# A change to a kernel

A Trainium2 kernel in raw Bass. Each change is traced through the code before it is run; then its result is given, and at the end why.

## The inputs

From the reference program:

~~~python
kernel_name = 'mk_lm_tower_d1_tok_ids512_r4_d8cc5d'
~~~

The reference program's inputs, by name, type and shape:

~~~text
x: int32 [32, 256]
L0_tok_emb_table: float32 [125, 128]
L0_tok_conv_w: float32 [128, 4, 2]
L0_attn_Wq: float32 [128, 128]
L0_attn_Wk: float32 [128, 128]
L0_attn_Wv: float32 [128, 128]
L0_attn_rel_pos_bias: float32 [1, 8, 127]
L0_ffn_gate_weight: float32 [16, 128]
L0_ffn_w1: float32 [16, 512, 128]
L0_ffn_w2: float32 [16, 128, 512]
~~~

## The kernel

This version passes the check below. Parts that the changes do not touch are left out, as marked.

~~~python
from contextlib import ExitStack
import concourse.bass as bass
from concourse import mybir
F32 = mybir.dt.float32
BF16 = mybir.dt.bfloat16
I32 = mybir.dt.int32
U32 = mybir.dt.uint32
ALU = mybir.AluOpType
ACT = mybir.ActivationFunctionType
AX = mybir.AxisListType
P = 128
BATCH, T, D = 32, 256, 128
NT = T // P
TILES = BATCH * NT
H, HD = 8, 16
VW = 32
VOCAB, CONTEXT, GROUP = 125, 2, 4
WINDOW = 64
NREL = 2 * WINDOW - 1
BIASW = NT * P + P
E, F = 16, 512
TOP_K = 2
CAP = BATCH * T + P
ZERO_ROW = E * CAP
BLOCKS = -(-(BATCH * T * TOP_K // P + E - 1) // 8) * 8
ZERO_PARTS = 16
UNROLL = 8
AHEAD = 2
EPS = 1e-5
TURNS = BLOCKS // UNROLL
assert TURNS - 2 == E
LOW = -3.0e38
TERMS = [(0, 0), (0, 1), (1, 0), (1, 1), (0, 2), (2, 0)]
KROWS = len(TERMS) * HD
POOL_CONSTANTS, DVE_CONSTANTS = 23, 16
IDENT_MADE, GROUPS_MADE = 7, 9
FIRST_STEP, LAST_STEP = -5, BATCH + 2
BIAS_STEP = -2
LOOP_FROM, LOOP_TO = 4, 24
def settled(eng, passed, b):
    if not isinstance(b.n, int):
        eng.sem_inc(passed, 1)
class Batch:
    def __init__(self, quad, off, in_loop):
        self.n = off + 4 * quad
        self.par = off % 2
        self.quarter = off % 4
        self.half = off // 2 + 2 * quad
        self.live = in_loop or 0 <= off < BATCH
def run_steps(eng, step):
    for s in range(FIRST_STEP, LOOP_FROM):
        step(lambda d: Batch(0, s + d, False))
    with eng.Fori(LOOP_FROM // 4, LOOP_TO // 4) as quad:
        for u in range(4):
            step(lambda d: Batch(quad, u + d, True))
    for s in range(LOOP_TO, LAST_STEP + 1):
        step(lambda d: Batch(0, s + d, False))
def run_turns(eng, turn):
    turn(0)
    with eng.Fori(1, TURNS - 1) as i:
        turn(i)
    turn(TURNS - 1)
def wait(eng, semaphore, count):
    if not isinstance(count, int) or count > 0:
        eng.wait_ge(semaphore, count)
def tower_kernel(nc, x, emb, conv_w, wq, wk, wv, rel_bias, gate_w, w1, w2, out):
    with ExitStack() as ctx:
        def sb(name, shape, dt=F32):
            return ctx.enter_context(nc.sbuf_tensor(name, shape, dt))
        def pb(name, shape=(P, 512), dt=F32):
            return ctx.enter_context(nc.psum_tensor(name, list(shape), dt))
        def sem(name):
            return ctx.enter_context(nc.semaphore(name))
        expert_rows = nc.dram_tensor("expert_rows", (ZERO_ROW + P, D), F32)
        bias_rows = nc.dram_tensor("bias_rows", (H, 512), F32)
# ... lines 76 to 80 left out
        earlier = sb("earlier", [P, P], BF16)
# ... lines 82 to 146 left out
        before = [sb(f"before{i}", [P, NT, E], BF16) for i in range(2)]
# ... lines 148 to 187 left out
        bank_a, bank_b, bank_c = pb("bank_a"), pb("bank_b"), pb("bank_c")
# ... lines 189 to 207 left out
        S = {n: sem(n) for n in names}
# ... lines 209 to 212 left out
        stacked = [sem(f"stacked{i}") for i in range(2)]
        STAT, LN2, RSTD2, ROUTE, COUNT, SLOT = 4, 4, 2, 8, 2, 4
        SP, PE, DVE = mybir.EngineType.SP, mybir.EngineType.PE, mybir.EngineType.DVE
        def plan_values(engine, at, largest_value):
            values = []
            for half in range(UNROLL // 4):
                _, four = nc.values_load_multi_w_load_instructions(
                    plan_i[0:1, bass.ds(at + 4 * half, 4)], engines=[engine], min_val=0, max_val=largest_value,
                    skip_runtime_bounds_check_because="the plan is made on the chip from counts and cut to this range")
                values += list(four)
            return values
        def zero_ends(eng, engine, half):
            for quad in range(2):
                first = E // 2 * half + 4 * quad
                _, ends = nc.values_load_multi_w_load_instructions(
                    end_i[0:1, first:first + 4], engines=[engine], min_val=0, max_val=ZERO_ROW - P,
                    skip_runtime_bounds_check_because="a region's start and a count of at most every token")
                for end in ends:
                    eng.dma_start(expert_rows[bass.ds(end, P), :], zeros[:, :]).then_inc(S["padded"], 16)
        def zero_sums(eng, first, last):
            eng.wait_ge(S["turned_mm"], H * BATCH)
            for i in range(first, last):
                part = sums[:, i * (E * F // ZERO_PARTS):(i + 1) * (E * F // ZERO_PARTS)]
                if eng is nc.vector:
                    ins = eng.memset(part, 0.0)
                else:
                    ins = eng.copy(part.rearrange("p (a b) -> p a b", b=P),
                                   zeros[:, :].unsqueeze(1).broadcast_to([P, E * F // ZERO_PARTS // P, P]))
                ins.then_inc(S["sums_zero"], 1)
        def route_logits(v, b):
            if b.live:
                v.wait_ge(S["logit_mm"], b.n + 1)
                v.tensor_copy(logits[:, :, :].rearrange("p t e -> p (t e)"), logit_ps).then_inc(S["route_dve"], 1)
        def route_largest(v, b):
            if b.live:
                v.wait_ge(S["route_dve"], ROUTE * b.n + 1)
                settled(v, S["vector_passed"], b)
                for t in range(NT):
                    v.max(largest[:, t, :], logits[:, t, :]).then_inc(S["route_dve"], 1)
        def route_index(v, b):
            if b.live:
                v.wait_ge(S["route_dve"], ROUTE * b.n + 1 + NT)
                settled(v, S["vector_passed"], b)
                for t in range(NT):
                    v.max_index(largest_at[:, t, :], largest[:, t, :], logits[:, t, :]).then_inc(S["route_dve"], 1)
        def route_choice(v, b):
            if b.live:
                v.wait_ge(S["route_dve"], ROUTE * b.n + 1 + 2 * NT)
                wait(v, S["chosen_kept"], b.n - 1)
                wait(v, S["slot_dve"], SLOT * b.n - SLOT)
                for k in range(TOP_K):
                    at = largest_at[:, :, k:k + 1].broadcast_to([P, NT, E])
                    ex = expert_f[:, :].unsqueeze(1).broadcast_to([P, NT, E])
                    v.tensor_tensor(chosen[b.par][:, k, :, :], ex, at, ALU.is_equal).then_inc(S["route_dve"], 1)
                v.tensor_tensor(gap_all[:, bass.ds(NT * b.n, NT)].unsqueeze(2), largest[:, :, 1:2],
                                largest[:, :, 0:1], ALU.subtract).then_inc(S["gap_done"], 1)
        def route_mask(v, b):
            if b.live:
                v.wait_ge(S["route_dve"], ROUTE * b.n + 1 + 2 * NT + TOP_K)
                v.wait_ge(S["gap_done"], b.n + 1)
                wait(v, S["rank_mm"], b.n - 1)
                wait(v, S["count_dve"], COUNT * b.n - COUNT)
                v.tensor_tensor(mask[b.par][:, :, :], chosen[b.par][:, 0, :, :], chosen[b.par][:, 1, :, :],
                                ALU.add).then_inc(S["route_dve"], 1)
        def route_count(v, b, tile):
            if b.live:
                cur, nxt, m = before[b.par], before[1 - b.par], mask[b.par]
                if tile == 0:
                    v.wait_ge(S["route_dve"], ROUTE * b.n + ROUTE)
                    wait(v, S["count_dve"], COUNT * b.n)
                    v.tensor_tensor(cur[:, 1, :], cur[:, 0, :], m[:, 0, :], ALU.add).then_inc(S["count_dve"], 1)
                else:
                    v.wait_ge(S["count_dve"], COUNT * b.n + 1)
                    wait(v, S["rank_mm"], b.n)
                    v.tensor_tensor(nxt[:, 0, :], cur[:, 1, :], m[:, 1, :], ALU.add).then_inc(S["count_dve"], 1)
        def place(v, b, stage):
            if not b.live:
                return
            if stage == 0:
                v.wait_ge(S["rank_mm"], b.n + 1)
                wait(v, S["slot_dve"], SLOT * b.n)
                v.tensor_tensor(slot[:, :, :], rank_ps.rearrange("p (t e) -> p t e", e=E),
                                region[:, :].unsqueeze(1).broadcast_to([P, NT, E]), ALU.add).then_inc(
                    S["slot_dve"], 1)
            if stage == 1:
                v.wait_ge(S["slot_dve"], SLOT * b.n + 1)
                v.tensor_tensor(slot_of[:, :, :, :], chosen[b.par][:, :, :, :],
                                slot[:, :, :].unsqueeze(1).broadcast_to([P, TOP_K, NT, E]), ALU.mult).then_inc(
                    S["slot_dve"], 1)
            if stage == 2:
                v.wait_ge(S["slot_dve"], SLOT * b.n + 2)
                v.tensor_reduce(slot_f[:, :], slot_of[:, :, :, :].rearrange("p k t e -> p (k t) e"), AX.X,
                                ALU.add).then_inc(S["slot_dve"], 1)
            if stage == 3:
                v.wait_ge(S["slot_dve"], SLOT * b.n + 3)
                wait(v, scattered[b.par], 16 * TOP_K * NT * b.half)
                v.tensor_copy(slot_i[b.par][:, :], slot_f[:, :]).then_inc(S["slot_dve"], 1)
        def finish_sync(sp):
            sp.wait_ge(S["plan_done"], 1)
# ... lines 312 to 314 left out
            for i in range(2):
                sp.wait_ge(scattered[i], 16 * TOP_K * TILES // 2)
            sp.wait_ge(S["val_mm"], 2 * BATCH)
            sp.wait_ge(S["plan_done"], 2)
            def load(turn):
                if not isinstance(turn, int):
                    sp.wait_ge(S["gates_done"], 1)
                    sp.dma_start(w2_nat[:, bass.ds(turn + -1, 1), :],
                                 w2[bass.ds(turn + -1, 1), :, :].rearrange("e d f -> d e f")).then_inc(S["w2_in"], 16)
                rows = plan_values(SP, UNROLL * turn, ZERO_ROW)
                for u, row in enumerate(rows):
                    wait(sp, S["block_turned"], UNROLL * turn + u - UNROLL + 1)
                    sp.dma_start(block_rows[u], expert_rows[bass.ds(row, P), :]).then_inc(block_in[u], 16)
# ... lines 328 to 333 left out
        def finish_scalar(act):
            act.wait_ge(S["gap_done"], BATCH)
            act.activation(gap_exp[:, :], gap_all[:, :], ACT.Exp).then_inc(S["gap_exp_done"], 1)
            act.wait_ge(S["plan_done"], 1)
            zero_ends(act, mybir.EngineType.Activation, 1)
            def copy_rows(k, u):
                act.wait_ge(S["block_turned"], k + 1)
                act.copy(blockT[u % 4], turn_ps[u % 4]).then_inc(S["blockT_done"], 1)
            def silu(k, u):
                act.wait_ge(S["up_mm"], k + 1)
                wait(act, S["summed"], k - 1)
                act.activation(hidden[u % 2], up_ps[u % 4][:, :], ACT.Silu).then_inc(S["silu_done"], 1)
            for u in range(AHEAD):
                copy_rows(u, u)
            def turn_of_blocks(turn):
                for u in range(UNROLL):
                    if not isinstance(turn, int) or turn < TURNS - 1 or u < UNROLL - AHEAD:
                        copy_rows(UNROLL * turn + u + AHEAD, u + AHEAD)
                    silu(UNROLL * turn + u, u)
# ... lines 353 to 357 left out
        def finish_vector(v):
            done = 0
            def link(ins):
                nonlocal done
                done += 1
                ins.then_inc(S["plan_dve"], 1)
                v.wait_ge(S["plan_dve"], done)
# ... lines 365 to 388 left out
            v.wait_ge(S["gap_exp_done"], 1)
            v.wait_ge(S["chosen_kept"], BATCH)
            v.wait_ge(S["val_mm"], 2 * BATCH)
            link(v.tensor_scalar(gap_exp1[:, :], gap_exp[:, :], 1.0, None, ALU.add))
            link(v.reciprocal(share[:, 0, :], gap_exp1[:, :]))
# ... lines 394 to 401 left out
            def add_hidden(turn):
                places = plan_values(DVE, 2 * P + UNROLL * turn, (E - 1) * F)
                for u, at in enumerate(places):
                    v.wait_ge(S["silu_done"], UNROLL * turn + u + 1)
                    wait(v, S["summed"], UNROLL * turn + u)
                    here = sums[:, bass.ds(at, F)]
                    v.tensor_tensor(here, here, hidden[u % 2], ALU.add).then_inc(S["summed"], 1)
# ... lines 409 to 428 left out
        def finish_tensor(pe):
            pe.wait_ge(S["count_dve"], COUNT * BATCH)
            pe.wait_ge(S["slot_dve"], SLOT * BATCH)
            pe.matmul(bank_c[:, 0:E], onesb[:, :], before[BATCH % 2][:, 0, :], start=True, stop=True).then_inc(
                S["count_mm"], 1)
# ... lines 434 to 436 left out
            mm.then_inc(S["plan_mm"], 1)
            pe.wait_ge(S["v_done"], BATCH)
            pe.wait_ge(S["w1_done"], BATCH)
            pe.wait_ge(S["o_norm_done"], BATCH)
            pe.wait_ge(S["oT_done"], BATCH)
            pe.wait_ge(S["plan_done"], 2)
            pe.wait_ge(S["exp_done"], H * BATCH)
            def turn_rows(turn, u):
                pe.wait_ge(block_in[u], 16 * turn + 16)
                pe.transpose(turn_ps[u % 4], block_rows[u], ident[:, :]).then_inc(S["block_turned"], 1)
            def products(turn):
                for u, at in enumerate(plan_values(PE, 2 * P + UNROLL * turn, (E - 1) * F)):
                    k = UNROLL * turn + u
                    if u < UNROLL - AHEAD:
                        turn_rows(turn, u + AHEAD)
                    elif not isinstance(turn, int) or turn < TURNS - 1:
                        turn_rows(turn + 1, u + AHEAD - UNROLL)
                    pe.wait_ge(S["blockT_done"], k + 1)
                    wait(pe, S["silu_done"], k - 3)
                    pe.matmul(up_ps[u % 4][:, :], blockT[u % 4], w1T[:, bass.ds(at, F)], start=True,
                              stop=True).then_inc(S["up_mm"], 1)
# ... lines 458 to 483 left out
        def _(sp):
# ... lines 485 to 489 left out
            def shift_bias():
                sp.wait_ge(S["bias_row"], 3)
                sp.dma_start(bias_rows[:, :], bias_ext[:, :]).then_inc(S["bias_in"], 16)
                sp.wait_ge(S["bias_in"], 16)
                shifted = bass.AP(bias_rows, 0, [[1, P], [512, H], [1, BIASW]])
                sp.dma_start(probs[:, :, 0:BIASW], shifted).then_inc(S["bias_wide"], 16)
            def step(at):
                if isinstance(at(0).n, int) and at(0).n == BIAS_STEP - 1:
                    shift_bias()
                b = at(5)
                if b.live:
                    wait(sp, S["onehot_done"], b.n - 1)
                    row = x[bass.ds(b.n, 1), :]
                    sp.dma_start(tok[b.par][:, :], row.partition_broadcast(P)).then_inc(tok_in[b.par], 16)
                    wait(sp, S["w1_mm"], b.n - 1)
                    rows = w1.rearrange("e f d -> (e f) d")[bass.ds(b.n * 2 * P, 2 * P), :]
                    sp.dma_start(w1_in[b.par][:, :, :], rows.rearrange("(t p) d -> p t d", p=P)).then_inc(
                        w1_loaded[b.par], 16)
                b = at(3)
                if b.live:
                    sp.wait_ge(S["split_pool"], b.n + 1)
                    sp.wait_ge(S["part2_done"], b.n + 1)
                    wait(sp, S["scores_mm"], H * b.n - H)
                    for i, (pq, pk) in enumerate(TERMS):
                        for side, part in ((0, pq), (1, pk)):
                            sp.dma_start(stack[b.par][i * HD:(i + 1) * HD, side, :, :],
                                         qk_part[b.par][:, side, part, :]).then_inc(stacked[b.par], 16)
            run_steps(sp, step)
            finish_sync(sp)
        @block.gpsimd
        def _(g):
            done = 0
            def tick(ins):
                nonlocal done
                done += 1
                ins.then_inc(S["const_pool"], 1)
            def made():
                g.wait_ge(S["const_pool"], done)
# ... lines 528 to 567 left out
            def step(at):
                b = at(-3)
                if b.live:
                    g.wait_ge(S["slot_dve"], SLOT * b.n + SLOT)
                    for k in range(TOP_K):
                        for t in range(NT):
# ... lines 574 to 586 left out
                        S["rstd_pool"], 1)
                b = at(3)
                if b.live:
                    g.wait_ge(S["rest_done"], b.n + 1)
                    g.wait_ge(S["part2_done"], b.n + 1)
                    part = qk_part[b.par]
                    g.tensor_tensor(part[:, :, 2, :], qk_rest[b.par][:, :, :], part[:, :, 1, :],
                                    ALU.subtract).then_inc(S["split_pool"], 1)
                b = at(-2)
                if b.live:
                    g.wait_ge(S["route_dve"], ROUTE * b.n + ROUTE)
                    keep = chosen_all[:, :, bass.ds(NT * b.n, NT), :]
                    settled(g, S["pool_passed"], b)
                    g.tensor_copy(keep, chosen[b.par][:, :, :, :]).then_inc(S["chosen_kept"], 1)
                b = at(1)
                if b.live:
                    g.wait_ge(S["scored_dve"], NT * H * b.n + NT * H)
                    wait(g, S["max_mm"], b.n - 1)
                    m, parts = row_max[b.par], max_parts[b.par]
                    settled(g, S["pool_passed"], b)
                    g.tensor_copy(parts[:, :, 0:H], m[:, :, :]).then_inc(S["max_split"], 1)
                    g.wait_ge(S["max_split"], 2 * b.n + 1)
                    g.tensor_tensor(parts[:, :, H:2 * H], m[:, :, :], parts[:, :, 0:H], ALU.subtract).then_inc(
                        S["max_split"], 1)
                b = at(-1)
                if b.live:
# ... lines 613 to 620 left out
        def _(act):
# ... lines 622 to 624 left out
            def step(at):
                def bias_piece(i):
                    if isinstance(at(0).n, int) and at(0).n == BIAS_STEP:
                        act.wait_ge(S["bias_ps"], i + 1)
                        act.copy(bias_flat[:, i * 512:(i + 1) * 512], bias_banks[i][:, :]).then_inc(
                            S["bias_done"], 1)
                def exp(b, h):
                    if b.live:
                        act.wait_ge(S["turned_mm"], H * b.n + h + 1)
                        wait(act, S["val_mm"], 2 * b.n - 1 + h // 4)
                        act.activation(probs[:, h, :], ps_turn[h % 2][:, :], ACT.Exp).then_inc(S["exp_done"], 1)
                exp(at(-1), 6)
                exp(at(-1), 7)
                b = at(0)
                if b.live:
                    act.wait_ge(S["max_mm"], b.n + 1)
                    wait(act, S["turned_mm"], H * b.n - H)
                    act.copy(maxT[b.par][0:2 * H, :], max_ps).then_inc(S["maxT_done"], 1)
                b = at(4)
                if b.live:
                    act.wait_ge(S["embed_mm"], b.n + 1)
                    if at(3).live:
                        act.wait_ge(S["xnT_mm"], at(3).n + 1)
                    h = hres[:, bass.ds(NT * b.n, NT), :].rearrange("p t d -> p (t d)")
                    act.activation(h, emb_ps, ACT.Relu).then_inc(S["relu_done"], 1)
                b = at(3)
                if b.live:
                    act.wait_ge(S["xnT_mm"], b.n + 1)
                    wait(act, S["v_mm"], b.n - 1)
                    act.copy(xnT[b.par][:, :], xnT_ps).then_inc(S["xnT_done"], 1)
                exp(at(0), 0)
                b = at(3)
                if b.live:
                    act.wait_ge(S["qk_mm"], b.n + 1)
                    wait(act, stacked[b.par], 32 * len(TERMS) * b.half)
                    act.copy(qk_part[b.par][:, :, 0, :], qk_ps.rearrange("p (s t) -> p s t", s=2)).then_inc(
                        S["part1_done"], 1)
                b = at(-2)
                if b.live:
                    act.wait_ge(S["xn2T_mm"], b.n + 1)
                    wait(act, S["logit_mm"], b.n)
                    act.copy(xn2T[:, :], xn2T_ps).then_inc(S["xn2T_done"], 1)
                b = at(-1)
                if b.live:
                    act.wait_ge(S["val_mm"], 2 * b.n + 2)
                    wait(act, S["o_mm"], b.n)
                    act.copy(oT[:, :], ps_val[:, :]).then_inc(S["oT_done"], 1)
                exp(at(0), 1)
                bias_piece(1)
                if isinstance(at(0).n, int) and at(0).n == BATCH:
                    zero_sums(act, 5, ZERO_PARTS)
                b = at(4)
                exp(at(0), 2)
                if b.live:
                    act.wait_ge(S["w1_mm"], b.n + 1)
                    act.copy(w1T[:, bass.ds(2 * P * b.n, 2 * P)], w1_ps).then_inc(S["w1_done"], 1)
                exp(at(0), 3)
                bias_piece(3)
                b = at(3)
                if b.live:
                    act.wait_ge(S["rest_done"], b.n + 1)
                    act.copy(qk_part[b.par][:, :, 1, :], qk_rest[b.par][:, :, :]).then_inc(S["part2_done"], 1)
                b = at(3)
                if b.live:
                    act.wait_ge(S["v_mm"], b.n + 1)
                    wait(act, S["val_mm"], 2 * b.n - 6)
                    act.copy(v_op[b.quarter][:, :, :, 0:HD],
                             v_ps.rearrange("p (t h d) -> p t h d", t=NT, d=HD)).then_inc(S["v_done"], 1)
                exp(at(0), 4)
                exp(at(0), 5)
# ... lines 695 to 698 left out
        def _(v):
# ... lines 700 to 717 left out
            for i in range(2):
                v.tensor_scalar(wqkT[:, i, :].rearrange("p (d h) -> p d h", h=H),
                                bank_a[:, i * P:(i + 1) * P].rearrange("p (h d) -> p d h", h=H),
                                HD ** -0.5 if i == 0 else 1.0, None, ALU.mult).then_inc(S["setup_dve"], 1)
            v.tensor_copy(wvT[:, :], bank_a[:, 2 * P:3 * P]).then_inc(S["setup_dve"], 1)
            v.tensor_copy(gateT[:, :], bank_a[:, 3 * P:3 * P + E]).then_inc(S["setup_dve"], 1)
# ... lines 724 to 740 left out
            def step(at):
                def bias_piece(i):
                    if isinstance(at(0).n, int) and at(0).n == BIAS_STEP:
                        v.wait_ge(S["bias_ps"], i + 1)
                        v.tensor_copy(bias_flat[:, i * 512:(i + 1) * 512], bias_banks[i][:, :]).then_inc(
                            S["bias_done"], 1)
                def score(h, t):
                    b = at(1)
                    if b.live:
                        if t == 0:
                            v.wait_ge(S["scores_mm"], H * b.n + h + 1)
                            wait(v, S["turned_mm"], H * b.n - 2 * H + h + 1)
                            if h == 0:
                                wait(v, S["max_split"], 2 * b.n - 2)
                            settled(v, S["vector_passed"], b)
                        u = P - P * t
                        v.tensor_tensor_reduce(scored[:, b.par, h, t * T:(t + 1) * T],
                                               ps_score[h % 2][:, t * T:(t + 1) * T], bias[:, h, u:u + T],
                                               1.0, LOW, ALU.add, ALU.max,
                                               row_max[b.par][:, t, h:h + 1]).then_inc(S["scored_dve"], 1)
                def tile_of(b, t):
                    return hres[:, bass.ds(NT * b.n + t, 1), :].rearrange("p t d -> p (t d)")
                if isinstance(at(1).n, int) and at(1).n == 0:
                    v.wait_ge(S["bias_done"], 6)
                score(0, 0)
                place(v, at(-3), 0)
                score(0, 1)
                b = at(4)
                if b.live:
                    v.wait_ge(tok_in[b.par], 16 * b.half + 16)
                    wait(v, S["embed_mm"], b.n - 1)
                    v.tensor_scalar(onehot[b.par][:, 1:1 + T], tok[b.par][:, :], float(VOCAB - 1), vocab_f[:, 0:1],
                                    ALU.min, ALU.is_equal).then_inc(S["onehot_done"], 1)
                place(v, at(-3), 1)
                b = at(-2)
                if b.live:
                    wait(v, S["xn2_done"], NT * b.n)
                    v.wait_ge(S["rstd2_pool"], RSTD2 * b.n + RSTD2)
                    wait(v, scattered[b.par], 16 * TOP_K * NT * b.half)
                    wait(v, S["xn2T_mm"], b.n - 1)
                    for t in range(NT):
                        v.tensor_scalar(xn2[b.par][:, t, :], tile_of(b, t), moments2[:, t, 0:1],
                                        rstd2[:, t:t + 1], ALU.subtract, ALU.mult).then_inc(S["xn2_done"], 1)
                score(1, 0)
                place(v, at(-3), 2)
# ... lines 786 to 789 left out
                b = at(3)
                if b.live:
                    v.wait_ge(S["part1_done"], b.n + 1)
                    wait(v, S["split_pool"], b.n - 1)
                    v.tensor_tensor(qk_rest[b.par][:, :, :], qk_ps.rearrange("p (s t) -> p s t", s=2),
                                    qk_part[b.par][:, :, 0, :], ALU.subtract).then_inc(S["rest_done"], 1)
                if isinstance(at(0).n, int) and at(0).n == BATCH + 1:
                    zero_sums(v, 0, 5)
                score(3, 0)
                b = at(4)
                if b.live:
                    v.wait_ge(S["relu_done"], b.n + 1)
                    wait(v, S["xn_done"], NT * b.n - NT)
                    settled(v, S["vector_passed"], b)
                    for t in range(NT):
                        v.bn_stats(stats[b.par][:, t, :], tile_of(b, t)).then_inc(S["stat_dve"], 1)
# ... lines 806 to 816 left out
                route_largest(v, at(-2))
                if b.live:
                    v.wait_ge(S["rstd_pool"], 2 * b.n + 2)
                    wait(v, S["xnT_mm"], b.n - 1)
                    for t in range(NT):
                        v.tensor_scalar(xn[b.par][:, t, :], tile_of(b, t), moments[b.par][:, t, 0:1],
                                        rstd[b.par][:, t:t + 1], ALU.subtract, ALU.mult).then_inc(S["xn_done"], 1)
                bias_piece(2)
                score(5, 1)
                route_index(v, at(-2))
                b = at(-1)
                if b.live:
                    v.wait_ge(S["o_mm"], b.n + 1)
                    o = o_ps.rearrange("p (c w) -> p c w", w=VW)
                    wait(v, S["o_norm_done"], b.n)
                    v.reciprocal(o_rec[:, :].unsqueeze(2), o[:, :, HD:HD + 1]).then_inc(S["o_chain"], 1)
                score(6, 0)
                route_choice(v, at(-2))
                if b.live:
                    v.wait_ge(S["o_chain"], b.n + 1)
                    wait(v, S["hres_done"], b.n)
                    v.tensor_tensor(o_norm[:, :, :].rearrange("p t (h d) -> p (t h) d", d=HD), o[:, :, 0:HD],
                                    o_rec[:, :].unsqueeze(2).broadcast_to([P, NT * H, HD]), ALU.mult).then_inc(
                        S["o_norm_done"], 1)
                score(6, 1)
                route_mask(v, at(-2))
                if b.live:
                    v.wait_ge(S["o_norm_done"], b.n + 1)
                    h = hres[:, bass.ds(NT * b.n, NT), :]
                    v.tensor_tensor(h, h, o_norm[:, :, :], ALU.add).then_inc(S["hres_done"], 1)
                bias_piece(4)
                score(7, 0)
                route_count(v, at(-2), 0)
                if b.live:
                    v.wait_ge(S["hres_done"], b.n + 1)
                    wait(v, S["xn2_done"], NT * b.n)
                    settled(v, S["vector_passed"], b)
                    for t in range(NT):
                        v.bn_stats(stats2[:, t, :], tile_of(b, t)).then_inc(S["ln2_dve"], 1)
# ... lines 856 to 865 left out
        def _(pe):
# ... lines 867 to 885 left out
            def step(at):
                def bias_piece(i):
                    if not isinstance(at(0).n, int) or at(0).n != BIAS_STEP:
                        return
                    pe.wait_ge(S["bias_wide"], 16)
                    pe.wait_ge(S["bias_row"], 3)
                    h, u = divmod(i * 512, BIASW)
                    done = 0
                    while done < 512:
                        n = min(BIASW - u, 512 - done)
                        mm = pe.matmul(bias_banks[i][:, done:done + n], anti[:, :], probs[:, h, u:u + n],
                                       start=True, stop=True)
                        done, u, h = done + n, 0, h + 1
                    mm.then_inc(S["bias_ps"], 1)
                def score(h):
                    b = at(1)
                    if b.live:
                        if h == 0:
                            pe.wait_ge(stacked[b.par], 32 * len(TERMS) * b.half + 32 * len(TERMS))
                        wait(pe, S["scored_dve"], NT * (H * b.n + h - 1))
                        st = stack[b.par]
                        for t in range(NT):
                            mm = pe.matmul(ps_score[h % 2][:, t * T:(t + 1) * T], st[:, 0, h, t * P:(t + 1) * P],
                                           st[:, 1, h, :], start=True, stop=True)
                        mm.then_inc(S["scores_mm"], 1)
                def turn(b, h):
                    if not b.live:
                        return
                    wait(pe, S["exp_done"], H * b.n + h - 1)
                    pe.wait_ge(S["scored_dve"], NT * (H * b.n + h + 1))
                    bank = ps_turn[h % 2]
                    for j in range(NT):
                        for t in range(NT):
# ... lines 919 to 921 left out
                    if h == 0:
                        pe.wait_ge(S["maxT_done"], b.n + 1)
                    pe.matmul(bank[:, :].rearrange("p (j t) -> p j t", j=NT), minus_sel[:, h, :],
                              maxT[b.par][:, :].unsqueeze(1).broadcast_to([P, NT, T]),
                              start=False, stop=True, skip_group_check=True).then_inc(S["turned_mm"], 1)
                def values(b, group):
                    if not b.live:
                        return
                    pe.wait_ge(S["exp_done"], H * b.n + 4 * group + 4)
                    pe.wait_ge(S["v_done"], b.n + 1)
                    if group == 0:
                        wait(pe, S["oT_done"], b.n)
                    for j in range(NT):
                        for q in range(4):
                            h = 4 * group + q
                            mm = pe.matmul(ps_val[VW * q:VW * (q + 1), group * T:(group + 1) * T],
                                           v_op[b.quarter][:, j, h, :], probs[:, h, j * T:(j + 1) * T],
                                           start=(j == 0), stop=(j == NT - 1))
                    mm.then_inc(S["val_mm"], 1)
                if isinstance(at(1).n, int) and at(1).n == 0:
                    pe.wait_ge(S["bias_done"], 6)
                score(0)
# ... lines 944 to 947 left out
                if b.live:
                    pe.wait_ge(S["max_split"], 2 * b.n + 2)
                    if at(-3).live:
                        wait(pe, S["slot_dve"], SLOT * at(-3).n + 1)
                    for t in range(NT):
                        mm = pe.transpose(max_ps[:, t * P:(t + 1) * P], max_parts[b.par][:, t, :], identb[:, :])
                    mm.then_inc(S["max_mm"], 1)
                b = at(4)
                if b.live:
                    pe.wait_ge(S["onehot_done"], b.n + 1)
                    wait(pe, S["v_done"], b.n - 1)
                    wait(pe, S["w1_done"], b.n)
                    for t in range(NT):
                        for k in range(CONTEXT):
                            mm = pe.matmul(emb_ps[:, t * D:(t + 1) * D],
                                           onehot[b.par][0:VOCAB, t * P + k:t * P + k + P], table[0:VOCAB, k, :],
                                           start=(k == 0), stop=(k == CONTEXT - 1))
                    mm.then_inc(S["embed_mm"], 1)
                b = at(3)
                if b.live:
                    pe.wait_ge(S["xn_done"], NT * b.n + NT)
                    wait(pe, S["v_done"], b.n)
                    pe.wait_ge(S["w1_done"], b.n + 1)
                    for t in range(NT):
                        mm = pe.transpose(xnT_ps[:, t * P:(t + 1) * P], xn[b.par][:, t, :], ident[:, :])
                    mm.then_inc(S["xnT_mm"], 1)
                bias_piece(0)
                score(2)
                turn(at(0), 0)
                b = at(3)
                if b.live:
                    pe.wait_ge(S["xnT_done"], b.n + 1)
                    prev = at(-2)
                    if prev.live:
                        pe.wait_ge(S["o_norm_done"], prev.n + 1)
                    for side in range(2):
                        mm = pe.matmul(qk_ps[:, side * T:(side + 1) * T], wqkT[:, side, :], xnT[b.par][:, :],
                                       start=True, stop=True)
                    mm.then_inc(S["qk_mm"], 1)
                b = at(-2)
                if b.live:
                    pe.wait_ge(S["xn2_done"], NT * b.n + NT)
                    if at(0).live:
                        pe.wait_ge(S["maxT_done"], at(0).n + 1)
                    elif at(-3).live:
                        pe.wait_ge(S["slot_dve"], SLOT * at(-3).n + 1)
                    for t in range(NT):
                        mm = pe.transpose(xn2T_ps[:, t * P:(t + 1) * P], xn2[b.par][:, t, :], ident[:, :])
                    mm.then_inc(S["xn2T_mm"], 1)
                bias_piece(1)
                values(at(-1), 1)
# ... lines 999 to 1001 left out
                if b.live:
                    pe.wait_ge(S["xn2T_done"], b.n + 1)
                    for t in range(NT):
                        mm = pe.matmul(logit_ps[:, t * E:(t + 1) * E], xn2T[:, t * P:(t + 1) * P], gateT[:, :],
                                       start=True, stop=True)
                    mm.then_inc(S["logit_mm"], 1)
                bias_piece(2)
                b = at(4)
                if b.live:
                    pe.wait_ge(w1_loaded[b.par], 16 * b.half + 16)
                    pe.wait_ge(S["relu_done"], b.n + 1)
                    prev = at(3)
                    if prev.live:
                        pe.wait_ge(S["xnT_done"], prev.n + 1)
                    for t in range(2):
                        mm = pe.transpose(w1_ps[:, t * P:(t + 1) * P], w1_in[b.par][:, t, :], ident[:, :])
                    mm.then_inc(S["w1_mm"], 1)
                score(4)
                turn(at(0), 2)
                bias_piece(3)
                b = at(-1)
                if b.live:
                    pe.wait_ge(S["oT_done"], b.n + 1)
                    other = at(3)
                    if other.live:
                        pe.wait_ge(S["part1_done"], other.n + 1)
                        pe.wait_ge(S["rest_done"], other.n + 1)
                    for t in range(NT):
                        for group in range(2):
                            c = t * 2 + group
                            mm = pe.transpose(o_ps[:, c * P:(c + 1) * P],
                                              oT[:, group * T + t * P:group * T + (t + 1) * P], ident[:, :])
                    mm.then_inc(S["o_mm"], 1)
                score(5)
                turn(at(0), 3)
                bias_piece(4)
                b = at(3)
                if b.live:
                    other = at(4)
                    if other.live:
                        pe.wait_ge(S["w1_done"], other.n + 1)
                    for t in range(NT):
                        mm = pe.matmul(v_ps[:, t * D:(t + 1) * D], xnT[b.par][:, t * P:(t + 1) * P], wvT[:, :],
                                       start=True, stop=True)
                    mm.then_inc(S["v_mm"], 1)
                score(6)
                turn(at(0), 4)
# ... lines 1049 to 1051 left out
                values(at(0), 0)
                b = at(-2)
                if b.live:
                    pe.wait_ge(S["route_dve"], ROUTE * b.n + ROUTE)
                    pe.wait_ge(S["count_dve"], COUNT * b.n + 1)
                    for t in range(NT):
                        pe.matmul(rank_ps[:, t * E:(t + 1) * E], earlier[:, :], mask[b.par][:, t, :],
                                  start=True, stop=False)
                        mm = pe.matmul(rank_ps[:, t * E:(t + 1) * E], onesb[:, :], before[b.par][:, t, :],
                                       start=False, stop=True)
                    mm.then_inc(S["rank_mm"], 1)
            run_steps(pe, step)
            finish_tensor(pe)
_INS = ["x", "L0_tok_emb_table", "L0_tok_conv_w", "L0_attn_Wq", "L0_attn_Wk", "L0_attn_Wv", "L0_attn_rel_pos_bias",
        "L0_ffn_gate_weight", "L0_ffn_w1", "L0_ffn_w2"]
def kernel(**inputs):
# ... lines 1068 to 1073 left out
    for name in _INS:
        a = _np.ascontiguousarray(inputs[name])
        arrays[f"in_{name}"] = a
        args.append(nc.dram_tensor(f"in_{name}", a.shape, _mybir.dt.from_np(a.dtype), kind="ExternalInput").ap())
    out = nc.dram_tensor("out_0", (BATCH, T, D), _mybir.dt.float32, kind="ExternalOutput").ap()
# ... lines 1079 to 1082 left out
~~~

## The check

Each version is built for the chip and then run in the instruction-level simulator with its race detector on. The run must end, and the outputs must be finite and agree with the reference within bounds. A version can fail by a data race, a semaphore race, a deadlock, NaN or inf, wrong values, a read of memory that it has not written, or a refusal by the build. The simulator fills memory that was never written with NaN and refuses most reads of bytes that still belong to an earlier tile. The race detector takes semaphore waits and drains, with what follows from them, as order. Queue order serves between TensorE's matmuls and transposes, except in the row-tile case below; on another engine it does not order a compute instruction's write after an earlier compute instruction's read, whatever the distance. It also counts as data races, when nothing orders them, two engines on one PSUM bank and 32-partition quadrant, reads included; two matmuls from different row tiles of one tiling mode into one bank and quadrant; and two Pool instructions in which different Q7 cores both read or both write the same 16 partitions, the cores being counted from each operand's start partition. A wait on an engine's compute instruction covers its earlier compute instructions. Most reads of SBUF or PSUM bytes last written under another tensor's name are refused, padding included.

## Change 1, to the kernel above

~~~diff
--- before.py
+++ after.py
@@ -258,8 +258,6 @@
         def route_choice(v, b):
             if b.live:
                 v.wait_ge(S["route_dve"], ROUTE * b.n + 1 + 2 * NT)
-                wait(v, S["chosen_kept"], b.n - 1)
-                wait(v, S["slot_dve"], SLOT * b.n - SLOT)
                 for k in range(TOP_K):
                     at = largest_at[:, :, k:k + 1].broadcast_to([P, NT, E])
                     ex = expert_f[:, :].unsqueeze(1).broadcast_to([P, NT, E])
@@ -269,9 +267,6 @@
         def route_mask(v, b):
             if b.live:
                 v.wait_ge(S["route_dve"], ROUTE * b.n + 1 + 2 * NT + TOP_K)
-                v.wait_ge(S["gap_done"], b.n + 1)
-                wait(v, S["rank_mm"], b.n - 1)
-                wait(v, S["count_dve"], COUNT * b.n - COUNT)
                 v.tensor_tensor(mask[b.par][:, :, :], chosen[b.par][:, 0, :, :], chosen[b.par][:, 1, :, :],
                                 ALU.add).then_inc(S["route_dve"], 1)
         def route_count(v, b, tile):
@@ -283,14 +278,12 @@
                     v.tensor_tensor(cur[:, 1, :], cur[:, 0, :], m[:, 0, :], ALU.add).then_inc(S["count_dve"], 1)
                 else:
                     v.wait_ge(S["count_dve"], COUNT * b.n + 1)
-                    wait(v, S["rank_mm"], b.n)
                     v.tensor_tensor(nxt[:, 0, :], cur[:, 1, :], m[:, 1, :], ALU.add).then_inc(S["count_dve"], 1)
         def place(v, b, stage):
             if not b.live:
                 return
             if stage == 0:
                 v.wait_ge(S["rank_mm"], b.n + 1)
-                wait(v, S["slot_dve"], SLOT * b.n)
                 v.tensor_tensor(slot[:, :, :], rank_ps.rearrange("p (t e) -> p t e", e=E),
                                 region[:, :].unsqueeze(1).broadcast_to([P, NT, E]), ALU.add).then_inc(
                     S["slot_dve"], 1)
@@ -498,17 +491,15 @@
                     shift_bias()
                 b = at(5)
                 if b.live:
-                    wait(sp, S["onehot_done"], b.n - 1)
+                    wait(sp, S["w1_mm"], b.n - 1)
                     row = x[bass.ds(b.n, 1), :]
                     sp.dma_start(tok[b.par][:, :], row.partition_broadcast(P)).then_inc(tok_in[b.par], 16)
-                    wait(sp, S["w1_mm"], b.n - 1)
                     rows = w1.rearrange("e f d -> (e f) d")[bass.ds(b.n * 2 * P, 2 * P), :]
                     sp.dma_start(w1_in[b.par][:, :, :], rows.rearrange("(t p) d -> p t d", p=P)).then_inc(
                         w1_loaded[b.par], 16)
                 b = at(3)
                 if b.live:
                     sp.wait_ge(S["split_pool"], b.n + 1)
-                    sp.wait_ge(S["part2_done"], b.n + 1)
                     wait(sp, S["scores_mm"], H * b.n - H)
                     for i, (pq, pk) in enumerate(TERMS):
                         for side, part in ((0, pq), (1, pk)):
@@ -587,7 +578,6 @@
                         S["rstd_pool"], 1)
                 b = at(3)
                 if b.live:
-                    g.wait_ge(S["rest_done"], b.n + 1)
                     g.wait_ge(S["part2_done"], b.n + 1)
                     part = qk_part[b.par]
                     g.tensor_tensor(part[:, :, 2, :], qk_rest[b.par][:, :, :], part[:, :, 1, :],
@@ -601,7 +591,6 @@
                 b = at(1)
                 if b.live:
                     g.wait_ge(S["scored_dve"], NT * H * b.n + NT * H)
-                    wait(g, S["max_mm"], b.n - 1)
                     m, parts = row_max[b.par], max_parts[b.par]
                     settled(g, S["pool_passed"], b)
                     g.tensor_copy(parts[:, :, 0:H], m[:, :, :]).then_inc(S["max_split"], 1)
@@ -631,43 +620,39 @@
                 def exp(b, h):
                     if b.live:
                         act.wait_ge(S["turned_mm"], H * b.n + h + 1)
-                        wait(act, S["val_mm"], 2 * b.n - 1 + h // 4)
                         act.activation(probs[:, h, :], ps_turn[h % 2][:, :], ACT.Exp).then_inc(S["exp_done"], 1)
                 exp(at(-1), 6)
                 exp(at(-1), 7)
                 b = at(0)
                 if b.live:
                     act.wait_ge(S["max_mm"], b.n + 1)
-                    wait(act, S["turned_mm"], H * b.n - H)
                     act.copy(maxT[b.par][0:2 * H, :], max_ps).then_inc(S["maxT_done"], 1)
                 b = at(4)
                 if b.live:
-                    act.wait_ge(S["embed_mm"], b.n + 1)
                     if at(3).live:
                         act.wait_ge(S["xnT_mm"], at(3).n + 1)
+                    else:
+                        act.wait_ge(S["embed_mm"], b.n + 1)
                     h = hres[:, bass.ds(NT * b.n, NT), :].rearrange("p t d -> p (t d)")
                     act.activation(h, emb_ps, ACT.Relu).then_inc(S["relu_done"], 1)
                 b = at(3)
                 if b.live:
-                    act.wait_ge(S["xnT_mm"], b.n + 1)
-                    wait(act, S["v_mm"], b.n - 1)
+                    if not at(4).live:
+                        act.wait_ge(S["xnT_mm"], b.n + 1)
                     act.copy(xnT[b.par][:, :], xnT_ps).then_inc(S["xnT_done"], 1)
                 exp(at(0), 0)
                 b = at(3)
                 if b.live:
                     act.wait_ge(S["qk_mm"], b.n + 1)
-                    wait(act, stacked[b.par], 32 * len(TERMS) * b.half)
                     act.copy(qk_part[b.par][:, :, 0, :], qk_ps.rearrange("p (s t) -> p s t", s=2)).then_inc(
                         S["part1_done"], 1)
                 b = at(-2)
                 if b.live:
                     act.wait_ge(S["xn2T_mm"], b.n + 1)
-                    wait(act, S["logit_mm"], b.n)
                     act.copy(xn2T[:, :], xn2T_ps).then_inc(S["xn2T_done"], 1)
                 b = at(-1)
                 if b.live:
                     act.wait_ge(S["val_mm"], 2 * b.n + 2)
-                    wait(act, S["o_mm"], b.n)
                     act.copy(oT[:, :], ps_val[:, :]).then_inc(S["oT_done"], 1)
                 exp(at(0), 1)
                 bias_piece(1)
@@ -687,7 +672,6 @@
                 b = at(3)
                 if b.live:
                     act.wait_ge(S["v_mm"], b.n + 1)
-                    wait(act, S["val_mm"], 2 * b.n - 6)
                     act.copy(v_op[b.quarter][:, :, :, 0:HD],
                              v_ps.rearrange("p (t h d) -> p t h d", t=NT, d=HD)).then_inc(S["v_done"], 1)
                 exp(at(0), 4)
@@ -749,9 +733,6 @@
                     if b.live:
                         if t == 0:
                             v.wait_ge(S["scores_mm"], H * b.n + h + 1)
-                            wait(v, S["turned_mm"], H * b.n - 2 * H + h + 1)
-                            if h == 0:
-                                wait(v, S["max_split"], 2 * b.n - 2)
                             settled(v, S["vector_passed"], b)
                         u = P - P * t
                         v.tensor_tensor_reduce(scored[:, b.par, h, t * T:(t + 1) * T],
@@ -768,16 +749,13 @@
                 b = at(4)
                 if b.live:
                     v.wait_ge(tok_in[b.par], 16 * b.half + 16)
-                    wait(v, S["embed_mm"], b.n - 1)
                     v.tensor_scalar(onehot[b.par][:, 1:1 + T], tok[b.par][:, :], float(VOCAB - 1), vocab_f[:, 0:1],
                                     ALU.min, ALU.is_equal).then_inc(S["onehot_done"], 1)
                 place(v, at(-3), 1)
                 b = at(-2)
                 if b.live:
-                    wait(v, S["xn2_done"], NT * b.n)
                     v.wait_ge(S["rstd2_pool"], RSTD2 * b.n + RSTD2)
                     wait(v, scattered[b.par], 16 * TOP_K * NT * b.half)
-                    wait(v, S["xn2T_mm"], b.n - 1)
                     for t in range(NT):
                         v.tensor_scalar(xn2[b.par][:, t, :], tile_of(b, t), moments2[:, t, 0:1],
                                         rstd2[:, t:t + 1], ALU.subtract, ALU.mult).then_inc(S["xn2_done"], 1)
@@ -790,7 +768,6 @@
                 b = at(3)
                 if b.live:
                     v.wait_ge(S["part1_done"], b.n + 1)
-                    wait(v, S["split_pool"], b.n - 1)
                     v.tensor_tensor(qk_rest[b.par][:, :, :], qk_ps.rearrange("p (s t) -> p s t", s=2),
                                     qk_part[b.par][:, :, 0, :], ALU.subtract).then_inc(S["rest_done"], 1)
                 if isinstance(at(0).n, int) and at(0).n == BATCH + 1:
@@ -799,7 +776,6 @@
                 b = at(4)
                 if b.live:
                     v.wait_ge(S["relu_done"], b.n + 1)
-                    wait(v, S["xn_done"], NT * b.n - NT)
                     settled(v, S["vector_passed"], b)
                     for t in range(NT):
                         v.bn_stats(stats[b.par][:, t, :], tile_of(b, t)).then_inc(S["stat_dve"], 1)
@@ -817,7 +793,6 @@
                 route_largest(v, at(-2))
                 if b.live:
                     v.wait_ge(S["rstd_pool"], 2 * b.n + 2)
-                    wait(v, S["xnT_mm"], b.n - 1)
                     for t in range(NT):
                         v.tensor_scalar(xn[b.par][:, t, :], tile_of(b, t), moments[b.par][:, t, 0:1],
                                         rstd[b.par][:, t:t + 1], ALU.subtract, ALU.mult).then_inc(S["xn_done"], 1)
@@ -828,13 +803,11 @@
                 if b.live:
                     v.wait_ge(S["o_mm"], b.n + 1)
                     o = o_ps.rearrange("p (c w) -> p c w", w=VW)
-                    wait(v, S["o_norm_done"], b.n)
                     v.reciprocal(o_rec[:, :].unsqueeze(2), o[:, :, HD:HD + 1]).then_inc(S["o_chain"], 1)
                 score(6, 0)
                 route_choice(v, at(-2))
                 if b.live:
                     v.wait_ge(S["o_chain"], b.n + 1)
-                    wait(v, S["hres_done"], b.n)
                     v.tensor_tensor(o_norm[:, :, :].rearrange("p t (h d) -> p (t h) d", d=HD), o[:, :, 0:HD],
                                     o_rec[:, :].unsqueeze(2).broadcast_to([P, NT * H, HD]), ALU.mult).then_inc(
                         S["o_norm_done"], 1)
@@ -849,7 +822,6 @@
                 route_count(v, at(-2), 0)
                 if b.live:
                     v.wait_ge(S["hres_done"], b.n + 1)
-                    wait(v, S["xn2_done"], NT * b.n)
                     settled(v, S["vector_passed"], b)
                     for t in range(NT):
                         v.bn_stats(stats2[:, t, :], tile_of(b, t)).then_inc(S["ln2_dve"], 1)
@@ -912,7 +884,6 @@
                     if not b.live:
                         return
                     wait(pe, S["exp_done"], H * b.n + h - 1)
-                    pe.wait_ge(S["scored_dve"], NT * (H * b.n + h + 1))
                     bank = ps_turn[h % 2]
                     for j in range(NT):
                         for t in range(NT):
@@ -928,7 +899,6 @@
                     if not b.live:
                         return
                     pe.wait_ge(S["exp_done"], H * b.n + 4 * group + 4)
-                    pe.wait_ge(S["v_done"], b.n + 1)
                     if group == 0:
                         wait(pe, S["oT_done"], b.n)
                     for j in range(NT):
@@ -956,7 +926,6 @@
                 if b.live:
                     pe.wait_ge(S["onehot_done"], b.n + 1)
                     wait(pe, S["v_done"], b.n - 1)
-                    wait(pe, S["w1_done"], b.n)
                     for t in range(NT):
                         for k in range(CONTEXT):
                             mm = pe.matmul(emb_ps[:, t * D:(t + 1) * D],
@@ -966,8 +935,8 @@
                 b = at(3)
                 if b.live:
                     pe.wait_ge(S["xn_done"], NT * b.n + NT)
-                    wait(pe, S["v_done"], b.n)
-                    pe.wait_ge(S["w1_done"], b.n + 1)
+                    if not at(4).live:
+                        wait(pe, S["v_done"], b.n)
                     for t in range(NT):
                         mm = pe.transpose(xnT_ps[:, t * P:(t + 1) * P], xn[b.par][:, t, :], ident[:, :])
                     mm.then_inc(S["xnT_mm"], 1)
@@ -987,9 +956,7 @@
                 b = at(-2)
                 if b.live:
                     pe.wait_ge(S["xn2_done"], NT * b.n + NT)
-                    if at(0).live:
-                        pe.wait_ge(S["maxT_done"], at(0).n + 1)
-                    elif at(-3).live:
+                    if not at(0).live and at(-3).live:
                         pe.wait_ge(S["slot_dve"], SLOT * at(-3).n + 1)
                     for t in range(NT):
                         mm = pe.transpose(xn2T_ps[:, t * P:(t + 1) * P], xn2[b.par][:, t, :], ident[:, :])
@@ -1009,10 +976,8 @@
                 b = at(4)
                 if b.live:
                     pe.wait_ge(w1_loaded[b.par], 16 * b.half + 16)
-                    pe.wait_ge(S["relu_done"], b.n + 1)
-                    prev = at(3)
-                    if prev.live:
-                        pe.wait_ge(S["xnT_done"], prev.n + 1)
+                    if not at(3).live:
+                        pe.wait_ge(S["relu_done"], b.n + 1)
                     for t in range(2):
                         mm = pe.transpose(w1_ps[:, t * P:(t + 1) * P], w1_in[b.par][:, t, :], ident[:, :])
                     mm.then_inc(S["w1_mm"], 1)
@@ -1024,7 +989,6 @@
                     pe.wait_ge(S["oT_done"], b.n + 1)
                     other = at(3)
                     if other.live:
-                        pe.wait_ge(S["part1_done"], other.n + 1)
                         pe.wait_ge(S["rest_done"], other.n + 1)
                     for t in range(NT):
                         for group in range(2):
@@ -1052,7 +1016,6 @@
                 values(at(0), 0)
                 b = at(-2)
                 if b.live:
-                    pe.wait_ge(S["route_dve"], ROUTE * b.n + ROUTE)
                     pe.wait_ge(S["count_dve"], COUNT * b.n + 1)
                     for t in range(NT):
                         pe.matmul(rank_ps[:, t * E:(t + 1) * E], earlier[:, :], mask[b.par][:, t, :],
~~~

### Trace

1. The diff in order.
- `route_choice` loses `chosen_kept` and `slot_dve` (buffer `chosen`); `route_mask` loses `gap_done`, `rank_mm`, `count_dve` (`mask`).
- `route_count` tile 1 loses `rank_mm` (`before`); `place` 0 loses `slot_dve` (`slot`).
- SP: the `tok` load is now guarded by `w1_mm` instead of `onehot_done`; the stack DMAs lose `part2_done`.
- Pool: the split loses `rest_done` (`qk_part`); the max split loses `max_mm` (`max_parts`).
- ACT loses `val_mm` (`probs`, `v_op`), `turned_mm` (`maxT`), `v_mm` (`xnT`), `stacked` (`qk_part`), `logit_mm` (`xn2T`), `o_mm` (`oT`); relu and the `xnT` copy make their waits conditional.
- DVE: score loses `turned_mm` and `max_split`; onehot, xn2, rest, bn_stats, xn, o_rec, o_norm and bn_stats2 each lose one or two.
- PE: turn loses `scored_dve`; values loses `v_done`; embed loses `w1_done`; xnT loses `w1_done` and makes `v_done` conditional; xn2T, w1, o and rank lose some.

2. Routing. Is `chosen[b.par]` free in step s=b+2? `place(at(-3), 1)` for b-1 waits `slot_dve` 4(b-1)+1, so all of b-2's placing is done. xn2 of b waits `rstd2_pool`, a Pool instruction of step b+1 placed after `chosen_kept` of b-1. Both reads are covered. For `mask` and `before`, `place` 0 of b-1 waits `rank_mm` ≥ b, earlier in the same step, and that rank matmul itself waited `count_dve` 2(b-1)+1. For `largest`, the next `route_largest` waits `route_dve` 8(b+1)+1, past the mask that follows the gap on DVE. Rank's dropped `route_dve` is inside `count_dve` 2b+1.

3. `slot`: stage 0 of b writes it; stage 1 of b-1 read it; stage 2 of b-1 waited 4(b-1)+2 on DVE in the preceding step. Covered.

4. `tok` and `onehot`. SP for b waits `w1_mm` ≥ b-1. PE runs embed of b-2 before w1 of b-2, and embed waits `onehot_done` b-1. The DMA thus follows the reader of `tok`, and `onehot` of b, which waits for that DMA, follows embed of b-2.

5. The qk chain. Does part1 of b overwrite `qk_part` while the DMAs of b-2 read it? It waits `qk_mm` b+1; in that PE step (b-3) `score(0)` for at(1)=b-2 waited `stacked` 192·(half of b-2)+192, which is 192·(half of b). That closes it. Those DMAs waited `split_pool` b-1, so `qk_rest` is free too. `part2_done` follows `rest_done` on ACT, and the split follows part2.

6. Scores and softmax. `row_max[b.par]`: the DVE score of b waits `scores_mm` 8b+1 from PE step b-1; PE's max transposes of b-2 had waited `max_split` 2b-2. `scored`: the transposes of b-2 head h precede score(h) of b on PE for the printed turns (the calls for heads 1, 5, 6 and 7 are in left-out lines, but `values(at(-1), 1)` needs the exps of 6 and 7). Turn's read: the max transposes waited `max_split` 2b+2, which Pool made after `scored_dve` 16b+16. The line assigning that block's batch is left out; the later `maxT_done` use agrees with at(0). `probs`: turn(b,0) follows `values(b-1, 0)`, and turn(b,4) follows `values(b-1, 1)`. `maxT`: `max_mm` b+1 comes after every turn of b-2.

7. ACT singles. `xn2T_mm` of b is issued after logits of b-1; `val_mm` 2b+2 after o of b-1; `v_mm` of b in PE step b-3 after `values(b-4, 1)`. TensorE's matmuls complete in program order by the Trainium skill's TensorE page, so these hold. Values' `v_done` precedes the exps on ACT.

8. DVE singles. `moments2` is rewritten after bn_stats2 of b; xn2 of b-1 read it in the same step. `route_logits` waits `logit_mm`, whose xn2T transposes waited `xn2_done` 2b (its call is left out, but `route_largest` needs its count). `moments`: relu of b waited `xnT_mm` b, hence `xn_done` 2b. `o_rec` and `o_norm`: hres and bn_stats2 of b-1 waited for their readers. `xn2`: `rank_mm` b covers the xn2T transposes.

9. Relu waits `xnT_mm` of at(3), issued after embed on PE; with at(3) dead it waits `embed_mm`. The w1 transposes drop `relu_done` and `xnT_done` when at(3) is live: qk of at(3) earlier in the step waited `xnT_done`, and ACT does relu before that copy. Sound.

10. Embed: is `wait(pe, S["w1_done"], b.n)` implied by `wait(pe, S["v_done"], b.n - 1)`? ACT in step b-5 copies w1 of b-1 and later v of b-2, so `v_done` b-1 covers it when b ≥ 2. Middle trip b=10: `v_done` 9 is v of batch 8, after w1 of batch 9. Fine.

11. First trips. b=0: nothing preceded. b=1, step -3: `v_done` count is 0, and the helper emits no wait for a constant count that is not positive. Batch 0's w1 was transposed and copied in step -4, where at(3) = -1 is dead, so no v stands behind it. The old `w1_done` ≥ 1 was the guard here.

12. Does something else order PE's embed of batch 1 after ACT's `act.copy(w1T..., w1_ps)` of batch 0? Embed waits `onehot_done` 2. Onehot of batch 1 waits `tok_in[1]`, whose SP DMA has `w1_mm` count 0, so no wait. DVE's printed step -4 waits are `relu_done` 1 and `rstd_pool`; relu precedes the w1 copy on ACT. The other printed PE blocks between are dead at step -4. xnT of batch 0 in step -3 waits only `xn_done` 2, since at(4) is live and its `v_done` is skipped; it lost `w1_done` 1 as well. No printed line orders that copy before either write.

13. Do the banks meet? The alias lines (189 to 207) are left out. The printed evidence: w1 transposes of batch 0 still wait `relu_done`, though they read only `w1_in` and `ident`; they write `w1_ps`, so relu's `emb_ps` shares something with it. v waits `w1_done` likewise. Relu waits `xnT_mm` before reading `emb_ps`, which a shared bank explains. So `w1_ps` lies in embed's bank by strong inference. The Trainium skill's PSUM page says a TensorE write and a ScalarE read in one bank and quadrant collide even at different columns.

14. Last trips: xnT of batch 31 has at(4) dead and waits `v_done` 31, which covers w1 of 31. Sound. No removed wait creates a cycle; the relu wait points to work PE issues without it.

15. Nearly every removal is implied by a longer chain. The exception is embed of batch 1 (and xnT of batch 0) against ACT's copy of batch 0's `w1_ps`, unordered on every schedule by the printed lines. The forecast is a data race as a PSUM bank conflict in the prologue; what remains open is the unprinted bank map.

Verdict before the run: it fails with a data race (chance of passing: 9 in 100).

### Result

The version failed with a data race.

~~~text
PsumBankConflict: PSUM bank conflict (core 0): PE WRITE(bank_a) and the earlier Activation READ(bank_a) both use PSUM bank 5, partitions 0-31, and nothing orders them: the earlier instruction is Activation instruction #4 and engine PE is only synchronized with Activation instructions through #3.
Prior Instruction I-1457 : ACT TensorCopy wait:S[w1_mm]>=1 out=[dt.float32@w1T_set:[[8192, 128], [1, 256]]] in=[dt.float32@bank_a_set+256:[[512, 128], [1, 256]]]  update:S[w1_done]++1
Current Instruction I-4606 :  PE Matmult wait:S[onehot_done]>=2 out=[dt.float32@bank_a_set:[[512, 128], [1, 128]]] in=[dt.float32@table_set:[[256, 125], [1, 128]], dt.float32@onehot1_set:[[257, 125], [1, 128]]] start_tensor_calc=True stop_tensor_calc=False tile_size=(128, 128) tile_position=(0, 0) 
~~~

## Trying a fix

Steps 11 to 13 found this fault. I-4606 waits `onehot_done` >= 2, so it is embed of batch 1; I-1457 waits `w1_mm` >= 1 and is the copy of batch 0, `w1_done` 1. The message confirms `bank_a`. Embed needs `w1_done` >= 1; supplied there, it covers the following xnT of batch 0 too.

~~~diff
--- before.py
+++ after.py
@@ -927,4 +927,5 @@
                     pe.wait_ge(S["onehot_done"], b.n + 1)
                     wait(pe, S["v_done"], b.n - 1)
+                    wait(pe, S["w1_done"], b.n)
                     for t in range(NT):
                         for k in range(CONTEXT):
~~~

At step -3 the count is 1, so PE holds embed of batch 1 until ACT has read batch 0's `w1_ps`; PE's later xnT of batch 0 inherits that order. From batch 2 on the count is already implied by `v_done`. The wait stood here in the passing kernel and adds no cycle, since the w1 transposes it needs come one step earlier. The remaining risk is a second dropped wait that rests on a left-out bank alias or call, hidden behind this early stop. Chance of passing: 87 in 100.

The patched version passed the check.

The run confirms that the restored `w1_done` wait closes the reported race and that no second fault hid behind it; the patched version was not run on a chip. The patch cures the fault. It gives up one removal of the change: the wait is needed for batch 1 and adds no order from batch 2 on, where `v_done` already implies it. xnT of batch 0 needs no mending of its own.

## Why change 1 failed

The deciding rule, stated in the check and on the Trainium skill's PSUM page, is that two engines may not touch one bank and quadrant unordered, even at different columns. Before the change, `wait(pe, S["w1_done"], b.n)` kept these matmuls behind ACT's copy.

By that page a chip does not arbitrate: if the accesses overlap it raises `PSUM_COLLISION` and the reader mostly gets wrong data. Whether they overlap in time here is not run.

The trace in hindsight. The forecast was right, by the real cause. Steps 11 to 13 decided it, and they hold in what they conclude, though step 12's list of DVE's printed step -4 waits omits the one on `tok_in[0]`, which orders nothing after ACT's copy.

Step 13 inferred the shared bank from the printed waits, the alias lines being left out; the message settles it. Steps 6 and 8 also leaned on left-out calls; the patched version, which keeps those removals, shows no race there.

To carry over. When a wait is dropped because a lagging semaphore implies it, evaluate the remaining count for the first batches: where it is 0 and the helper emits nothing, check what else gives the order that the dropped wait gave. In PSUM that includes another engine's access to the same bank and 32-partition quadrant, whatever the columns.
